# Spreading the deferred work of the attention loop: a separate queue for the row-maximum turns, and at most one deferred piece at each of two points per step

A Trainium2 kernel in raw Bass, reviewed for correctness before it was run.

## The reference

~~~python
import numpy as np
import jax
import jax.numpy as jnp
def _softmax(x, axis=-1):
    return jax.nn.softmax(x, axis=axis)
def _gelu(x):
    return jax.nn.gelu(x, approximate=True)
def _silu(x):
    return jax.nn.silu(x)
def _sigmoid(x):
    return jax.nn.sigmoid(x)
def _layernorm(x, axis=-1, eps=1e-05):
    m = jnp.mean(x, axis=axis, keepdims=True)
    v = jnp.var(x, axis=axis, keepdims=True)
    return (x - m) / jnp.sqrt(v + eps)
def _scatter_add(tgt, idx, src, axis=0):
    return tgt.at[idx].add(src)
def _segment_sum(src, seg, n):
    return jax.ops.segment_sum(src, seg, n)
kernel_name = 'mk_adaln_d2_jaxref_r8_c4432d'
def setup_inputs(seed: int=0):
    np.random.seed(seed)
    _w = jnp.asarray
    def _L0_attn_setup():
        import jax, jax.numpy as jnp
        import numpy as np
        INDIM = 128
        NHEADS = 16
        DK = INDIM // NHEADS
        DV = INDIM // NHEADS
        B, S = (4, 256)
        key = jax.random.key(seed)
        ks = jax.random.split(key, 5)
        x = jax.random.normal(ks[0], (B, S, INDIM), dtype=jnp.float32)
        std_qk = np.sqrt(2.0 / (INDIM + DK)).astype(np.float32)
        std_v = np.sqrt(2.0 / (INDIM + DV)).astype(np.float32)
        Wq = jax.random.normal(ks[1], (NHEADS * DK, INDIM), dtype=jnp.float32) * std_qk
        Wk = jax.random.normal(ks[2], (NHEADS * DK, INDIM), dtype=jnp.float32) * std_qk
        Wv = jax.random.normal(ks[3], (NHEADS * DV, INDIM), dtype=jnp.float32) * std_v
        std_o = np.sqrt(2.0 / (NHEADS * DV + INDIM)).astype(np.float32)
        Wo = jax.random.normal(ks[4], (INDIM, NHEADS * DV), dtype=jnp.float32) * std_o
        bq = jnp.zeros((NHEADS * DK,), jnp.float32)
        bk = jnp.zeros((NHEADS * DK,), jnp.float32)
        bv = jnp.zeros((NHEADS * DV,), jnp.float32)
        bo = jnp.zeros((INDIM,), jnp.float32)
        return {'x': x, 'Wq': Wq, 'bq': bq, 'Wk': Wk, 'bk': bk, 'Wv': Wv, 'bv': bv, 'Wo': Wo, 'bo': bo}
    _L0_attn_in = _L0_attn_setup()
    def _L0_ffn_setup():
        import jax, jax.numpy as jnp
        import numpy as np
        B, S, H = (2, 256, 128)
        N, F, SF, K = (16, 128, 512, 1)
        key = jax.random.key(seed)
        ks = jax.random.split(key, 7)
        std = 0.02
        return {'hidden_states': jax.random.normal(ks[0], (B, S, H), dtype=jnp.float32), 'router_w': jax.random.normal(ks[1], (N, H), dtype=jnp.float32) * std, 'gate_up_proj': jax.random.normal(ks[2], (N, H, 2 * F), dtype=jnp.float32) * std, 'down_proj': jax.random.normal(ks[3], (N, F, H), dtype=jnp.float32) * std, 'shared_gate_w': jax.random.normal(ks[4], (SF, H), dtype=jnp.float32) * std, 'shared_up_w': jax.random.normal(ks[5], (SF, H), dtype=jnp.float32) * std, 'shared_down_w': jax.random.normal(ks[6], (H, SF), dtype=jnp.float32) * std}
    _L0_ffn_in = _L0_ffn_setup()
    _L0_c = _w((lambda *s: np.random.randn(*s).astype(np.float32) * 0.05)(1, 128))
    _L0_wmod = _w((lambda *s: np.random.randn(*s).astype(np.float32) * 0.05)(128, 6 * 128) * 128 ** (-0.5))
    def _L1_attn_setup():
        import jax, jax.numpy as jnp
        import numpy as np
        B, T, C = (4, 256, 128)
        NQ, D = (8, C // 8)
        key = jax.random.key(seed)
        ks = jax.random.split(key, 6)
        s = 0.02
        return {'x': jax.random.normal(ks[0], (B, T, C), dtype=jnp.float32), 'Wk': jax.random.normal(ks[1], (C, D), dtype=jnp.float32) * s, 'Wv': jax.random.normal(ks[2], (C, D), dtype=jnp.float32) * s, 'Wq': jax.random.normal(ks[3], (NQ, C, D), dtype=jnp.float32) * s, 'Wp': jax.random.normal(ks[4], (NQ * D, C), dtype=jnp.float32) * s, 'bp': jnp.zeros((C,), dtype=jnp.float32)}
    _L1_attn_in = _L1_attn_setup()
    def _L1_ffn_setup():
        import jax, jax.numpy as jnp
        import numpy as np
        DIM = 128
        def _reference_tuple_inner(x, W_r, W_k, W_v, mu_r, mu_k):
            B, T, C = x.shape
            x_prev = jnp.concatenate([jnp.zeros((B, 1, C), x.dtype), x[:, :-1, :]], axis=1)
            xr = mu_r * x + (1.0 - mu_r) * x_prev
            xk = mu_k * x + (1.0 - mu_k) * x_prev
            r = jax.nn.sigmoid(jnp.einsum('btc,dc->btd', xr, W_r))
            k = jnp.einsum('btc,dc->btd', xk, W_k)
            k_act = jnp.square(jax.nn.relu(k))
            out = r * jnp.einsum('btc,dc->btd', k_act, W_v)
            new_state = x[:, -1, :]
            return (out, new_state)
        key = jax.random.key(seed)
        ks = jax.random.split(key, 6)
        B, T, C = (8, 256, DIM)
        x = jax.random.normal(ks[0], (B, T, C), dtype=jnp.float32)
        s = 1.0 / np.sqrt(C)
        W_r = jax.random.uniform(ks[1], (C, C), jnp.float32, -s, s)
        W_k = jax.random.uniform(ks[2], (C, C), jnp.float32, -s, s)
        W_v = jax.random.uniform(ks[3], (C, C), jnp.float32, -s, s)
        mu_r = jax.random.uniform(ks[4], (C,), jnp.float32)
        mu_k = jax.random.uniform(ks[5], (C,), jnp.float32)
        return {'x': x, 'W_r': W_r, 'W_k': W_k, 'W_v': W_v, 'mu_r': mu_r, 'mu_k': mu_k}
    _L1_ffn_in = _L1_ffn_setup()
    _L1_c = _w((lambda *s: np.random.randn(*s).astype(np.float32) * 0.05)(1, 128))
    _L1_wmod = _w((lambda *s: np.random.randn(*s).astype(np.float32) * 0.05)(128, 6 * 128) * 128 ** (-0.5))
    _d = {'L0_attn_x': _L0_attn_in['x'], 'L0_attn_Wq': _L0_attn_in['Wq'], 'L0_attn_bq': _L0_attn_in['bq'], 'L0_attn_Wk': _L0_attn_in['Wk'], 'L0_attn_bk': _L0_attn_in['bk'], 'L0_attn_Wv': _L0_attn_in['Wv'], 'L0_attn_bv': _L0_attn_in['bv'], 'L0_attn_Wo': _L0_attn_in['Wo'], 'L0_attn_bo': _L0_attn_in['bo'], 'L0_ffn_router_w': _L0_ffn_in['router_w'], 'L0_ffn_gate_up_proj': _L0_ffn_in['gate_up_proj'], 'L0_ffn_down_proj': _L0_ffn_in['down_proj'], 'L0_ffn_shared_gate_w': _L0_ffn_in['shared_gate_w'], 'L0_ffn_shared_up_w': _L0_ffn_in['shared_up_w'], 'L0_ffn_shared_down_w': _L0_ffn_in['shared_down_w'], 'L0_c': _L0_c, 'L0_wmod': _L0_wmod, 'L1_attn_Wk': _L1_attn_in['Wk'], 'L1_attn_Wv': _L1_attn_in['Wv'], 'L1_attn_Wq': _L1_attn_in['Wq'], 'L1_attn_Wp': _L1_attn_in['Wp'], 'L1_attn_bp': _L1_attn_in['bp'], 'L1_ffn_W_r': _L1_ffn_in['W_r'], 'L1_ffn_W_k': _L1_ffn_in['W_k'], 'L1_ffn_W_v': _L1_ffn_in['W_v'], 'L1_ffn_mu_r': _L1_ffn_in['mu_r'], 'L1_ffn_mu_k': _L1_ffn_in['mu_k'], 'L1_c': _L1_c, 'L1_wmod': _L1_wmod}
    _x0 = _d['L0_attn_x']
    _d['L0_attn_x'] = jax.random.normal(jax.random.fold_in(jax.random.key(seed), 1), (1, 2048, 128), dtype=_x0.dtype)
    del _x0
    return _d
def reference(L0_attn_x, L0_attn_Wq, L0_attn_bq, L0_attn_Wk, L0_attn_bk, L0_attn_Wv, L0_attn_bv, L0_attn_Wo, L0_attn_bo, L0_ffn_router_w, L0_ffn_gate_up_proj, L0_ffn_down_proj, L0_ffn_shared_gate_w, L0_ffn_shared_up_w, L0_ffn_shared_down_w, L0_c, L0_wmod, L1_attn_Wk, L1_attn_Wv, L1_attn_Wq, L1_attn_Wp, L1_attn_bp, L1_ffn_W_r, L1_ffn_W_k, L1_ffn_W_v, L1_ffn_mu_r, L1_ffn_mu_k, L1_c, L1_wmod):
    def _L0_attn_ref(x, Wq, bq, Wk, bk, Wv, bv, Wo, bo):
        import jax, jax.numpy as jnp
        import numpy as np
        INDIM = 128
        NHEADS = 16
        DK = INDIM // NHEADS
        DV = INDIM // NHEADS
        B, S = (4, 256)
        b, s, _ = x.shape
        q = (x @ Wq.T + bq).reshape(b, s, NHEADS, DK)
        k = (x @ Wk.T + bk).reshape(b, s, NHEADS, DK)
        v = (x @ Wv.T + bv).reshape(b, s, NHEADS, DV)
        w = jnp.einsum('bshd,bzhd->bhsz', q, k)
        w = w / jnp.sqrt(jnp.float32(DV))
        w = jax.nn.softmax(w, axis=-1)
        vw = jnp.einsum('bhsz,bzhd->bshd', w, v)
        vw = vw.reshape(b, s, NHEADS * DV)
        out = vw @ Wo.T + bo
        return out
    def _L0_ffn_ref(hidden_states, router_w, gate_up_proj, down_proj, shared_gate_w, shared_up_w, shared_down_w):
        import jax, jax.numpy as jnp
        import numpy as np
        B, S, H = (2, 256, 128)
        N, F, SF, K = (16, 128, 512, 1)
        b, s, h = hidden_states.shape
        hidden = hidden_states.reshape(-1, h)
        t = hidden.shape[0]
        logits = hidden @ router_w.T
        top_vals, top_idx = jax.lax.top_k(logits, K)
        scores = jnp.full_like(logits, -jnp.inf)
        scores = scores.at[jnp.arange(t)[:, None], top_idx].set(top_vals)
        scores = jax.nn.sigmoid(scores.astype(jnp.float32)).astype(hidden.dtype)
        routed_in = hidden[None, :, :] * scores.T[:, :, None]
        gate_up = jnp.einsum('nth,nhf->ntf', routed_in, gate_up_proj)
        gate, up = jnp.split(gate_up, 2, axis=-1)
        routed_out = jnp.einsum('ntf,nfh->nth', up * jax.nn.silu(gate), down_proj)
        expert_sum = routed_out.sum(axis=0)
        shared = jax.nn.silu(hidden @ shared_gate_w.T) * (hidden @ shared_up_w.T) @ shared_down_w.T
        return (shared + expert_sum).reshape(b, s, h)
    def _L1_attn_ref(x, Wk, Wv, Wq, Wp, bp):
        import jax, jax.numpy as jnp
        import numpy as np
        B, T, C = (4, 256, 128)
        NQ, D = (8, C // 8)
        b, t, c = x.shape
        scale = c ** (-0.5)
        k = x @ Wk
        v = x @ Wv
        q = jnp.einsum('btc,qcd->bqtd', x, Wq)
        wei = jnp.einsum('bqtd,bsd->bqts', q, k) * scale
        causal = jnp.tril(jnp.ones((t, t), dtype=bool))
        wei = jnp.where(causal, wei, -jnp.inf)
        wei = jax.nn.softmax(wei, axis=-1)
        out = jnp.einsum('bqts,bsd->btqd', wei, v)
        out = out.reshape(b, t, -1)
        return out @ Wp + bp
    def _L1_ffn_ref(x, W_r, W_k, W_v, mu_r, mu_k):
        import jax, jax.numpy as jnp
        import numpy as np
        DIM = 128
        def _reference_tuple_inner(x, W_r, W_k, W_v, mu_r, mu_k):
            B, T, C = x.shape
            x_prev = jnp.concatenate([jnp.zeros((B, 1, C), x.dtype), x[:, :-1, :]], axis=1)
            xr = mu_r * x + (1.0 - mu_r) * x_prev
            xk = mu_k * x + (1.0 - mu_k) * x_prev
            r = jax.nn.sigmoid(jnp.einsum('btc,dc->btd', xr, W_r))
            k = jnp.einsum('btc,dc->btd', xk, W_k)
            k_act = jnp.square(jax.nn.relu(k))
            out = r * jnp.einsum('btc,dc->btd', k_act, W_v)
            new_state = x[:, -1, :]
            return (out, new_state)
        return _reference_tuple_inner(x, W_r, W_k, W_v, mu_r, mu_k)[0]
    x = L0_attn_x
    mod = (_silu(L0_c) @ L0_wmod).reshape(L0_c.shape[0], 6, 1, -1)
    sa, ca, ga, sb, cb, gb = (mod[:, 0], mod[:, 1], mod[:, 2], mod[:, 3], mod[:, 4], mod[:, 5])
    ga = (2 * (ga >= 0) - 1) * jnp.maximum(jnp.abs(ga), 0.25)
    gb = (2 * (gb >= 0) - 1) * jnp.maximum(jnp.abs(gb), 0.25)
    h = _layernorm(x, axis=-1) * (1 + ca) + sa
    x = x + ga * _L0_attn_ref(h, L0_attn_Wq, L0_attn_bq, L0_attn_Wk, L0_attn_bk, L0_attn_Wv, L0_attn_bv, L0_attn_Wo, L0_attn_bo)
    h = _layernorm(x, axis=-1) * (1 + cb) + sb
    x = x + gb * _L0_ffn_ref(h, L0_ffn_router_w, L0_ffn_gate_up_proj, L0_ffn_down_proj, L0_ffn_shared_gate_w, L0_ffn_shared_up_w, L0_ffn_shared_down_w)
    mod = (_silu(L1_c) @ L1_wmod).reshape(L1_c.shape[0], 6, 1, -1)
    sa, ca, ga, sb, cb, gb = (mod[:, 0], mod[:, 1], mod[:, 2], mod[:, 3], mod[:, 4], mod[:, 5])
    ga = (2 * (ga >= 0) - 1) * jnp.maximum(jnp.abs(ga), 0.25)
    gb = (2 * (gb >= 0) - 1) * jnp.maximum(jnp.abs(gb), 0.25)
    h = _layernorm(x, axis=-1) * (1 + ca) + sa
    x = x + ga * _L1_attn_ref(h, L1_attn_Wk, L1_attn_Wv, L1_attn_Wq, L1_attn_Wp, L1_attn_bp)
    h = _layernorm(x, axis=-1) * (1 + cb) + sb
    x = x + gb * _L1_ffn_ref(h, L1_ffn_W_r, L1_ffn_W_k, L1_ffn_W_v, L1_ffn_mu_r, L1_ffn_mu_k)
    return x
_drawn_inputs = setup_inputs
def setup_inputs(seed=0):
    import zlib
    import numpy as np
    out = dict(_drawn_inputs(seed))
    spreads = {'L0_attn_bq': (0.0, 0.8),
     'L0_attn_bk': (0.0, 2.0),
     'L0_attn_bv': (0.0, 0.344),
     'L0_attn_bo': (0.0, 0.325),
     'L1_attn_bp': (0.0, 1.227)}
    factors = {'L0_ffn_router_w': 8.0,
     'L0_ffn_gate_up_proj': 8.0,
     'L0_ffn_down_proj': 8.0,
     'L0_ffn_shared_gate_w': 8.0,
     'L0_ffn_shared_up_w': 8.0,
     'L0_ffn_shared_down_w': 8.0,
     'L1_attn_Wk': 8.0,
     'L1_attn_Wv': 8.0,
     'L1_attn_Wq': 8.0,
     'L1_attn_Wp': 8.0,
     'L1_ffn_W_r': 8.0,
     'L1_ffn_W_k': 2.967,
     'L1_ffn_W_v': 2.759,
     'L1_ffn_mu_r': 8.0,
     'L1_ffn_mu_k': 4.663}
    for name, (base, spread) in spreads.items():
        noise = np.random.default_rng([zlib.crc32(name.encode()), seed]).standard_normal(out[name].shape)
        drawn = base * np.exp(spread * noise) if base else spread * noise
        out[name] = jnp.asarray(drawn.astype(out[name].dtype))
    for name, factor in factors.items():
        out[name] = (out[name] * factor).astype(out[name].dtype)
    return out
~~~

## The kernel before

This version passed the check below.

Parts that the change does not touch are left out, as marked.

~~~python
import concourse.bass as bass
from concourse import mybir
from contextlib import ExitStack
F32 = mybir.dt.float32
BF16 = mybir.dt.bfloat16
ALU = mybir.AluOpType
ACT = mybir.ActivationFunctionType
AX = mybir.AxisListType
S = 2048
NC_ = 4
CH = 512
EPS = 1e-5
NEG = -1e30
LEAD = 5
NT = 31
PW = 129
U32 = mybir.dt.uint32
I32 = mybir.dt.int32
def adaln_two_layers(nc, A, out):
    ctx = ExitStack()
    with ctx:
        def sb(name, shape, dt=F32):
            return ctx.enter_context(nc.sbuf_tensor(name, shape, dt))
        def pb(name, shape):
            return ctx.enter_context(nc.psum_tensor(name, shape, F32))
        queues = {"pe": [], "dv": [], "ac": [], "po": [], "sp": []}
        sems, counts = {}, {}
        def sem(name):
            if name not in sems:
                sems[name] = ctx.enter_context(nc.semaphore(name))
                counts[name] = 0
            return sems[name]
        def add(eng, fn, sig=None, after=(), by=1):
            tok = None
            if sig is not None:
                sem(sig)
                counts[sig] += by
                tok = (sig, counts[sig])
            queues[eng].append((fn, sig, by, [t for t in after if t is not None]))
            return tok
        def dma(dst, src, sig, after=(), eng="sp"):
            return add(eng, lambda e: e.dma_start(dst, src), sig, after, by=16)
        def run(name, e):
            seen = {}
            for fn, sig, by, after in queues[name]:
                for s, v in after:
                    if seen.get(s, 0) < v:
                        e.wait_ge(sems[s], v)
                        seen[s] = v
                ins = fn(e)
                if sig is not None:
                    ins.then_inc(sems[sig], by)
        Qs = sb("Qs", [128, 16, 2 * CH], BF16)
# ... lines 54 to 60 left out
        PT = [sb(f"PT{i}", [128, 1024]) for i in range(4)]
# ... lines 62 to 87 left out
        XP = sb("XP", [128, 16, PW])
        OH = sb("OH", [128, 16, 16])
# ... lines 90 to 92 left out
        LT = sb("LT", [128, 16, 16])
# ... lines 94 to 121 left out
        sorted_x = nc.dram_tensor("sorted_x", [NT * 128, PW], F32).ap()
        sorted_y = nc.dram_tensor("sorted_y", [NT * 128, 128], F32).ap()
        scratch = {n: nc.dram_tensor(f"rows_{n}", [6, 16 if n == "k1" else 128, S], BF16).ap() for n in ("q", "k", "q1", "k1")}
# ... lines 125 to 134 left out
        lwa = dma(wm_sb[0][:, 0:256], A["L0_wmod"][:, 0:256], "ld_wa", eng="ac")
        lx.append(dma(xs[:, 4:8, :], xd[:, 4:8, :], "ld_x1"))
        for dst, src in ((wkT, A["L0_attn_Wk"]), (wqT, A["L0_attn_Wq"])):
            l0 = dma(dst[:, :], src, "ld_w0")
# ... lines 139 to 199 left out
        def mod_columns(items, ready):
# ... lines 201 to 205 left out
            for i in range(2):
                ks = [k for i_, k in items if i_ == i]
                if not ks:
                    continue
                o = 4 * i + ks[0]
                t = add("dv", lambda e, i=i, o=o, ks=ks: e.tensor_copy(mc[:, i, ks[0]:ks[-1] + 1], Mb[:, o:o + len(ks)]), "dv_set", [tm])
                t = add("dv", lambda e, i=i, ks=ks: e.tensor_scalar(mc[:, i, ks[0] + 1:ks[-1] + 1:2], mc[:, i, ks[0] + 1:ks[-1] + 1:2],
                                                                    1.0, None, ALU.add), "dv_set", [t])
                free["M"] = t
                for k in ks:
                    tmc[i, k] = t
        def gates():
# ... lines 218 to 236 left out
        def ln_a(c, x_ready, xt=None):
            own = xt is None
            xh_free = xh_tok[c % 2] if own else t_zx
            if xt is None:
                xt = lambda t: xh[:, t % 8, :]
            for t_ in range(4 * c, 4 * c + 4):
# ... lines 243 to 255 left out
        def ln_b(c, layer, second, bank, bkey, hT_free):
            d, xt, own = ln_tok[c]
            k = 2 if second else 0
            for j in range(4):
                p = add("pe", lambda e, j=j: e.transpose(bank[:, 128 * j:128 * j + 128], xt(4 * c + j), idf[:, :]),
# ... lines 261 to 270 left out
        split_state = {"n": 0, "wr": [[] for _ in range(5)]}
        def split(bank, bkey, ready, rows, bias, scale, place, sub="po", defer=False):
            n = split_state["n"]
            split_state["n"] += 1
            s = n if n < 3 else 3 + n % 2
            prev = split_state["wr"][s]
            f = (qf[0:rows, n % 2, :], (PT[0][:, 0:CH], PT[0][:, CH:], Os[:, 0, :])[n % 3][0:rows])[n < 3]
            parts = (q3[0:rows, n % 2, :, :],
                     PT[1 + n % 3][0:rows, 0:768].bitcast(BF16).rearrange("p (s n) -> p s n", s=3))[n < 3]
            if bias is None:
                a = add("ac", lambda e: e.activation(f, bank[0:rows, :], ACT.Copy, scale=scale), "ac_sp", [ready] + prev)
            else:
                a = add("ac", lambda e: e.activation(f, bank[0:rows, :], ACT.Identity, bias=bias, scale=scale), "ac_sp",
                        [ready, tbq] + prev)
# ... lines 285 to 288 left out
            def rest():
# ... lines 290 to 293 left out
                return split_state["wr"][s]
            return rest if defer else rest()
        RUNS = {"q": ((0, 3, 0), (3, 2, 1), (5, 1, 2)), "k": ((0, 3, 0), (3, 2, 0), (5, 1, 0))}
        def store_rows(kind, scr, parts, sig, tok):
            rows, _, n = parts.shape
            for j, k, p0 in RUNS[kind]:
                src = parts[:, p0:p0 + k, :] if kind == "k" else parts[:, p0:p0 + 1, :].to_broadcast([rows, k, n])
                t = dma(scr[j:j + k].rearrange("s p n -> p s n"), src, sig, [tok])
            return t
        t_q, t_k, t_v, hts = [], [], [], []
        def slab0(which, c, parts, tok):
            cols = slice(CH * c, CH * c + CH) if which == "k" else slice(CH * (c % 2), CH * (c % 2) + CH)
            scr = scratch[which][:, :, CH * c:CH * c + CH]
            tw = store_rows(which, scr, parts, f"sw{which}{c}", tok)
            def load():
                for par in range(2):
                    slab = Ks[48 * par:48 * par + 48, :, cols] if which == "k" else Qs[48 * par:48 * par + 48, par:16:2, cols]
                    done = dma(slab, scr.rearrange("j (d two h) n -> two (j d) h n", two=2, h=8)[par], f"sl{which}{c}",
                               [tw] + ([t_qz[c % 2]] + q_free.get(c, []) if which == "q" else []))
                (t_k if which == "k" else t_q).append(done)
            loads.append(load)
            return [tw]
        loads = []
        def load_slabs(keep=0):
            while len(loads) > keep:
                loads.pop(0)()
        q_free = {}
        def project_k(c, bank, key):
            p = add("pe", lambda e: e.matmul(bank[:, :], wkT[:, :], hc(c), start=True, stop=True), "pe_pr", [hts[c][0], free[key], l0])
            rest = split(bank, key, p, 128, bk[:, :], 1.0, lambda parts, g: slab0("k", c, parts, g), "dv", defer=True)
            return rest
        def project_q(c, bank=Mb, key="M", sub="po", defer=False):
            p = add("pe", lambda e: e.matmul(bank[:, :], wqT[:, :], hc(c), start=True, stop=True), "pe_pr", [hts[c][0], free[key], l0])
            rest = split(bank, key, p, 128, bqs[:, :], 8.0 ** -0.5, lambda parts, g: slab0("q", c, parts, g), sub, defer=True)
            if defer:
                return rest
            rest()
            load_slabs()
        def project_v(c):
            bank, key = ((Ob, "O"), (Mb, "M"))[c % 2]
            for j in range(4):
                p = add("pe", lambda e, j=j: e.matmul(bank[:, 128 * j:128 * j + 128], hc(c, 128 * j, 128 * j + 128), wvT[:, :],
                                                      start=True, stop=True), "pe_pr", [free[key], hts[c][0], lv])
            for j in range(4):
                t = add("dv", lambda e, j=j: e.tensor_tensor(
                    Va[:, 4 * c + j, :, 0:8], bank[:, 128 * j:128 * j + 128].rearrange("p (h d) -> p h d", d=8),
                    bvB[:, :].rearrange("p (h d) -> p h d", d=8), ALU.add), "dv_v", [p, t_va[c], lv])
            free[key] = t
            t_v.append(t)
        def turn0(c):
            hts.append(ln_b(c, 0, False, At[c % 2][:, 0:CH], f"A{c % 2}", None))
        def output_bias0(c):
            return add("po", lambda e: e.tensor_tensor(xs[:, 4 * c:4 * c + 4, :], xs[:, 4 * c:4 * c + 4, :],
                       boB[:, :].unsqueeze(1).to_broadcast([128, 4, 128]), ALU.add), "po_xb", [hts[c][1], R["dn"]])
        def attention(L, units, smm, stmm, vmm, width, dcols, d_ready, shift_dst, wout, t_wout, x_ready, s_ready, st_ready,
                      before=(), hooks=(), on_chunk=None):
            nU = len(units)
            steps = [(u, kt) for u in range(nU) for kt in range(width(u, None))]
            stiles = []
            for u in range(nU):
                stiles += [(u,) + x for x in smm(u, None)]
            n_of = [width(u, None) for u in range(nU)]
            state = {"si": 0, "b": 2, "hook": None}
            now = [-2]
            later = {}
            shift = [None] * nU
            x_done = {}
            def at(step, fn):
                later.setdefault(step, []).append(fn)
            def emit_s(J):
                i = state["si"]
                if i >= len(stiles):
                    return
                state["si"] += 1
                u, qt, h4, kb, mms = stiles[i]
                state["b"] = (state["b"] + 1) % 3
                if state["b"] == 2 and J >= 0 and (state["hook"] == now[0] or any(k <= now[0] + 1 for k in later)):
                    state["b"] = 0
                key, bank = (("S0", Sb[0]), ("S1", Sb[1]), ("M", Mb))[state["b"]]
                for m, (o, lt, rh, start, stop) in enumerate(mms):
                    p = add("pe", lambda e, o=o, lt=lt, rh=rh, start=start, stop=stop: e.matmul(
                        bank[:, o[0]:o[1]], lt, rh, start=start, stop=stop, skip_group_check=not start),
                        f"at_S", [free[key]] + (s_ready(u, kb) if m == 0 else []))
                n = max(o[1] for o, *_ in mms)
                t_mx = free[key] = add("dv", lambda e: e.tensor_reduce(mx[:, u, 4 * qt + h4, kb:kb + 1], bank[:, 0:n], AX.X, ALU.max),
                               f"at_mx", [p])
                last = i + 1 == len(stiles) or stiles[i + 1][0] != u
                if last:
                    nk = max(x[3] for x in stiles if x[0] == u) + 1
                    a = add("dv", lambda e: e.tensor_reduce(nm[:, u, :], mx[:, u, :, 0:nk], AX.X, ALU.max, negate=True),
                            f"at_nm", [t_mx])
                    nv = nm[:, u, :]
                    rv = nr[:, u, :]
                    z = n3[:, u, :, :, :].rearrange("p q h s -> p (q h) s")
                    a = add("po", lambda e: e.tensor_copy(z[:, :, 0], nv), f"at_n3", [a])
                    a = add("po", lambda e: e.tensor_tensor(rv, nv, z[:, :, 0], ALU.subtract), f"at_n3", [a])
                    a = add("po", lambda e: e.tensor_copy(z[:, :, 1], rv), f"at_n3", [a])
                    t_n3 = add("po", lambda e: e.tensor_tensor(z[:, :, 2], rv, z[:, :, 1], ALU.subtract), f"at_n3", [a])
                    def turn():
                        Mh = Mb[:, :].bitcast(BF16)
                        for qt_ in range(4):
                            p = add("pe", lambda e, qt_=qt_: e.transpose(Mh[0:12, 128 * qt_:128 * qt_ + 128],
                                    n3[:, u, qt_, :, :].rearrange("p h s -> p (h s)"), idb[:, :]),
                                    f"at_mT", [t_n3, free["M"], t_idb])
                        a = add("ac", lambda e: e.activation(nrow[:, u % 2, :], Mh[0:12, 0:CH], ACT.Copy), f"at_nr",
                                [p, shift[u - 2] if u >= 2 else shift0[u % 2]])
                        free["M"] = a
                        for h4_ in range(4):
                            shift[u] = dma(shift_dst(u, h4_), nrow[3 * h4_:3 * h4_ + 3, u % 2, :], f"at_sh{u % 4}", [a])
                    at(J + 2, turn)
            shift0 = attention.shift_last
            pv_tok = {}
            ex_tok = {}
            def emit_st(j, pair):
                u, kt = steps[j]
                lo, mms = stmm(u, kt, pair)
                for m, (o, lt, rh, start, stop) in enumerate(mms):
                    p = add("pe", lambda e, o=o, lt=lt, rh=rh, start=start, stop=stop: e.matmul(
                        At[pair][:, o[0]:o[1]], lt, rh, start=start, stop=stop, skip_group_check=not start),
                        f"at_T", [free[f"A{pair}"], shift[u]] + (st_ready(u) if m == 0 else []))
                slot = (2 * j + pair) % 4
                ai = At[pair][:, :].rearrange("p (i n) -> p i n", i=2)[:, :, lo:CH]
                ao = PT[slot][:, :].rearrange("p (i n) -> p i n", i=2)[:, :, lo:CH]
                t = add("ac", lambda e: e.activation(ao, ai, ACT.Exp), f"at_ex", [p, pv_tok.get((j - 2, pair))])
                free[f"A{pair}"] = t
                ex_tok[(j, pair)] = t
            def emit_pv(j, pair):
                if j < 0:
                    return
                u, kt = steps[j]
                lo = width(u, kt)
                slot = (2 * j + pair) % 4
                for i in range(2):
                    g = 2 * pair + i
                    p = add("pe", lambda e, g=g, i=i: e.matmul(Ob[32 * g:32 * g + 32, lo:CH], vmm(u, kt, g),
                            PT[slot][:, CH * i + lo:CH * i + CH], start=(kt == 0), stop=True,
                            skip_group_check=(kt > 0), tile_position=(0, 32 * g)), f"at_pv", [ex_tok[(j, pair)], free["O"], d_ready(u, kt)])
                pv_tok[(j, pair)] = p
                if kt == n_of[u] - 1 and pair == 1:
                    finish(u, j, p)
            def finish(u, j, p):
                c, quad = units[u]
                p_last = p
                prev = os_tok[u % 2]
                o = add("ac", lambda e: e.activation(Os[:, u % 2, :], Ob[:, :], ACT.Copy), f"at_os", [p, prev])
                free["O"] = o
                def turn():
                    for qt in range(4):
                        p = add("pe", lambda e, qt=qt: e.transpose(Mb[:, 128 * qt:128 * qt + 128],
                                Os[:, u % 2, 128 * qt:128 * qt + 128], idf[:, :]), f"at_oT", [o, free["M"]])
                    os_tok[u % 2] = p
                    Mq = Mb[:, :].rearrange("p (x w) -> p x w", w=32)
                    r = add("dv", lambda e: e.reciprocal(rl[:, u, :], Mq[:, :, dcols]), f"at_rl", [p])
                    nq = 128 // (4 * dcols)
                    for qt in range(4):
                        w = add("dv", lambda e, qt=qt: e.tensor_tensor(
                            vw[:, c % 2, qt, 4 * dcols * quad:4 * dcols * quad + 4 * dcols].rearrange("p (g d) -> p g d", d=dcols),
                            Mq[:, 4 * qt:4 * qt + 4, 0:dcols],
                            rl[:, u, 4 * qt:4 * qt + 4].unsqueeze(2).to_broadcast([128, 4, dcols]), ALU.mult),
                            f"at_vw", [r, vw_tok[c % 2]])
                    free["M"] = w
                    if quad == nq - 1:
                        def back():
                            for qt in range(4):
                                p = add("pe", lambda e, qt=qt: e.transpose(Mb[:, 128 * qt:128 * qt + 128],
                                        vw[:, c % 2, qt, :], idf[:, :]), f"at_wT", [w, free["M"]])
                            vw_tok[c % 2] = p
                            a = add("ac", lambda e: e.activation(vwT[:, c % 2, :], Mb[:, :], ACT.Copy), f"at_wc",
                                    [p, y_tok[c % 2]])
                            free["M"] = a
                            at(now[0] + 1, lambda: project(a))
                        def project(a):
                            for qt in range(4):
                                p = add("pe", lambda e, qt=qt: e.matmul(Mb[:, 128 * qt:128 * qt + 128],
                                        vwT[:, c % 2, 128 * qt:128 * qt + 128], wout[:, :], start=True, stop=True),
                                        f"at_y", [a, R[t_wout], free["M"]])
                            y_tok[c % 2] = p
                            xv = xs[:, 4 * c:4 * c + 4, :]
                            x = add("dv", lambda e: e.tensor_tensor(xv, xv, Mb[:, :].rearrange("p (t n) -> p t n", t=4), ALU.add),
                                    f"at_x", [p, ("po_xb", counts["po_xb"])])
                            free["M"] = x
                            x_done[c] = x
                            if on_chunk:
                                on_chunk(c, x, p_last, at, now[0])
                        at(now[0] + 1, back)
                at(now[0] + 2, turn)
            os_tok, vw_tok, y_tok = attention.os_tok, attention.vw_tok, attention.y_tok
            for J0, fn in hooks:
                at(J0, fn)
            def do_later():
                while True:
                    ks = [k for k in later if k <= now[0]]
                    if not ks:
                        break
                    for k in sorted(ks):
                        state["hook"] = now[0]
                        for fn in later.pop(k):
                            fn()
            starts = [sum(n_of[:u]) for u in range(nU)]
            of_unit = [len([1 for x in stiles if x[0] == u]) for u in range(nU)]
            def due(j):
                return sum(n for n, s0_ in zip(of_unit, starts) if s0_ - LEAD <= j)
            for J in range(len(steps) + 1):
                now[0] = J
                if J == 0:
                    first = len([1 for x in stiles if x[0] == 0])
                    for fn in before:
                        if callable(fn):
                            fn()
                        else:
                            for _ in range(fn):
                                emit_s(-2)
                    while state["si"] < first:
                        emit_s(-2)
                k = 0
                for j2 in range(J, len(steps)):
                    k = max(k, -(-(due(j2) - state["si"]) // (j2 - J + 1)))
                do_later()
                order = (1, 3, 0, 4, 2)
                parts = [k // 5 + (1 if order.index(i) < k % 5 else 0) for i in range(5)]
                def s_part(i):
                    for _ in range(parts[i]):
                        emit_s(J)
                s_part(0)
                if J < len(steps):
                    emit_st(J, 0)
                s_part(1)
                emit_pv(J - 1, 0)
                s_part(2)
                emit_pv(J - 1, 1)
                s_part(3)
                if J < len(steps):
                    emit_st(J, 1)
                s_part(4)
            while later:
                now[0] += 1
                do_later()
            attention.shift_last = [shift[nU - 2], shift[nU - 1]] if nU % 2 == 0 else [shift[nU - 1], shift[nU - 2]]
            attention.last_pv = pv_tok[(len(steps) - 1, 1)]
            attention.last_ex = [free["A0"], free["A1"]]
            return x_done
        attention.shift_last = [None, None]
        attention.os_tok, attention.vw_tok, attention.y_tok = [None, None], [None, None], [None, None]
        units0 = [(c, q) for c in range(4) for q in range(4)]
        def s0(u, _):
            c, quad = units0[u]
            r = []
            order = [(qt, kb) for kb in range(4) for qt in range(4)] if u == 0 else [(qt, kb) for qt in range(4) for kb in range(4)]
            for qt, kb in order:
                for h4 in range(4):
                    hd = 4 * quad + h4
                    q0 = CH * (c % 2) + 128 * qt
                    r.append((qt, h4, kb, [((0, CH), Qs[0:96, hd, q0:q0 + 128], Ks[0:96, hd // 2, CH * kb:CH * kb + CH], True, True)]))
            return r
        def st0(u, kt, pair):
            c, quad = units0[u]
            q0 = CH * (c % 2)
            return 0, [((CH * i, CH * i + CH), Ks[0:99, (4 * quad + 2 * pair + i) // 2, 128 * kt:128 * kt + 128],
                        Qs[0:99, 4 * quad + 2 * pair + i, q0:q0 + CH], True, True) for i in range(2)]
        def sh0(u, h4):
            c, quad = units0[u]
            return Qs[96:99, 4 * quad + h4, CH * (c % 2):CH * (c % 2) + CH]
        R = {}
        def route(c, bank, key):
            ts = slice(4 * c, 4 * c + 4)
            R[c] = ln_b(c, 0, True, bank[:, :], key, hts[c][0])
            for j in range(4):
                p = add("pe", lambda e, j=j: e.matmul(bank[:, 16 * j:16 * j + 16], hc(c, 128 * j, 128 * j + 128), rwT[:, :],
                                                      start=True, stop=True), "ff_lg", [R[c][0], free[key], l1])
            a = add("dv", lambda e: e.tensor_copy(lg, bank[:, 0:64].rearrange("p (t n) -> p t n", t=4)), "ff_r", [p])
            free[key] = a
            b4 = lambda v: v.to_broadcast([128, 4, 16])
            a = add("dv", lambda e: e.tensor_reduce(lm[:, ts], lg, AX.X, ALU.max), "ff_r", [a])
            a = add("dv", lambda e: e.tensor_tensor(eq, lg, b4(lm[:, ts].unsqueeze(2)), ALU.is_equal), "ff_r", [a])
            a = add("dv", lambda e: e.tensor_tensor(wv_, eq, b4(desc[:, :].unsqueeze(1)), ALU.mult), "ff_r", [a, R["desc"]])
            a = add("dv", lambda e: e.tensor_reduce(wm[:, :], wv_, AX.X, ALU.max), "ff_r", [a])
            a = add("dv", lambda e: e.tensor_tensor(OH[:, ts, :], wv_, b4(wm[:, :].unsqueeze(2)), ALU.is_equal), "ff_r", [a])
            R["oh"] = add("dv", lambda e: e.tensor_copy(OHb[:, ts, :], OH[:, ts, :]), "ff_r", [a])
        def next_q(c, x, p, at, now):
            if c + 2 < 4:
                q_free[c + 2] = [p]
                at(now + 1, lambda: project_q(c + 2))
            if c < 3:
                at(now + 3, lambda: ln_a(c, x, lambda t: XP[:, t, 0:128]))
                at(now + 6, lambda: ln_n(c))
                at(now + 8, lambda: route(c, Mb, "M"))
        ams = [PT[2][:, 0:CH], PT[2][:, CH:], PT[3][:, 0:CH], PT[3][:, CH:]]
        bsg, bt = (PT[i][:, :].rearrange("p (k n) -> p k n", k=2) for i in range(2))
        am_free, bt_tok, bsg_tok = [None] * 4, [None, None], [None, None]
        hfree, xd1, pend = {}, {}, []
        def shared_up(c, bl):
            k, s = bl % 2, bl % 4
            pvs = ("at_pv", counts["at_pv"])
            G, U = At[k][:, 0:CH], At[k][:, CH:]
            for W, O_ in ((sgT, G), (suT, U)):
                p = add("pe", lambda e, W=W, O_=O_: e.matmul(O_, W[:, 128 * bl:128 * bl + 128], hc(c), start=True, stop=True),
# ... lines 590 to 597 left out
        def shared_down(c, bl, s, tok):
            bank, key = ((Ob, "O"), (Sb[1], "S1"))[c % 2]
            for j in range(4):
                p = add("pe", lambda e, j=j: e.matmul(bank[:, 128 * j:128 * j + 128], ams[s][:, 128 * j:128 * j + 128], sdT[:, bl, :],
                        start=(bl == 0 and j == 0), stop=True, skip_group_check=not (bl == 0 and j == 0)), "ff_y",
                        [tok, free[key], R["dn"]])
            am_free[s] = p
# ... lines 605 to 609 left out
        def shared_block(c, bl):
            pend.append((c, bl) + shared_up(c, bl))
            if len(pend) > 2:
                shared_down(*pend.pop(0))
        def shared_flush():
            while pend:
                shared_down(*pend.pop(0))
        tcs = mod_silu()
        ln_a(0, lx[0])
# ... lines 619 to 645 left out
        for c in range(1, 4):
            t_va.append(add("po", lambda e, c=c: e.memset(Va[:, 4 * c:4 * c + 4, :, :], 1.0), "c4"))
        t_idb = add("po", lambda e: e.tensor_copy(idb[:, :], idf[:, :]), "c1", [t_id])
        t_k1 = add("po", lambda e: e.memset(Ks[96:128, :, :].bitcast(U32), 0x3F803F80), "c4", [t_idb])
        t_qz.append(add("po", lambda e: e.memset(Qs[:, :, CH:2 * CH].bitcast(F32), 0.0), "c4", [t_k1]))
        for c in range(4):
            project_v(c)
# ... lines 653 to 667 left out
        xd0 = attention(0, units0, s0, st0, lambda u, kt, g: Va[:, kt, 4 * units0[u][1] + g, :],
                        lambda u, kt: 16 if kt is None else 0, 8, lambda u, kt: t_v[kt // 4], sh0, woT, "wo", None,
                        lambda u, kb: [t_k[kb], t_q[units0[u][0]]],
                        lambda u: [t_k1, t_q[units0[u][0]]],
# ... lines 672 to 684 left out
        for t in range(15):
            p = add("pe", lambda e, t=t: e.matmul(Mb[:, 16 * t + 16:256].rearrange("p (t n) -> p t n", n=16), onesb[:, :],
                    OHb[:, t:t + 1, :].to_broadcast([128, 15 - t, 16]), start=False, stop=True, skip_group_check=True), "ff_rk")
        for t in range(16):
            p = add("pe", lambda e, t=t: e.matmul(Sb[0][:, 0:16], onesb[:, :], OHb[:, t, :], start=(t == 0), stop=(t == 15)),
# ... lines 690 to 720 left out
        a = add("dv", lambda e: e.tensor_reduce(ef, cm2, AX.X, ALU.add), "ff_p", [a])
        a = add("dv", lambda e: e.tensor_scalar(ef, ef, 15.0, 128.0, ALU.min, ALU.mult), "ff_p", [a])
        a = add("dv", lambda e: e.tensor_scalar(ef, ef, itf[:, 32:33], None, ALU.add), "ff_p", [a])
        t_idx = add("dv", lambda e: e.tensor_copy(idxu[:, :], ef), "ff_p", [a])
# ... lines 725 to 728 left out
        XS = Vf[:, 0:NT * PW].rearrange("p (i n) -> p i n", i=NT)
        NW = 16
# ... lines 731 to 734 left out
        YS = Kf[:, 0:NT * 128].rearrange("p (i n) -> p i n", i=NT)
# ... lines 736 to 743 left out
        for b_ in range(0, NT, 4):
            e_ = min(b_ + 4, NT)
            t = dma(XS[:, b_:e_, :], sorted_x.rearrange("(i p) n -> p i n", p=128)[:, b_:e_, :], f"xs{b_}", [t_sx, pv0])
            for i in range(b_, e_):
# ... lines 748 to 776 left out
        def st_y(i):
# ... lines 778 to 782 left out
            bf["y"][k] = y
            if i % 4 == 3 or i == NT - 1:
                b_ = i // 4 * 4
                R["yd"] = dma(sorted_y.rearrange("(i p) n -> p i n", p=128)[:, b_:i + 1, :], YS[:, b_:i + 1, :], "yd", [y])
            if i + NW < NT:
                fetch_w(i + NW)
        for i in range(NT + 6):
            if i < NT:
                st_t1(i)
            for lag, fn in ((2, st_gu), (4, st_t2), (6, st_y)):
                if 0 <= i - lag < NT:
                    fn(i - lag)
        free["A0"], free["A1"] = bf["t1"][(NT - 1) % 2], bf["gu"][(NT - 1) % 2]
        free["S0"], free["S1"] = bf["t2"]
# ... lines 797 to 809 left out
        F = {"down": hfree}
        t_q1, t_kk, t_v1s, h1 = [], [], [], []
        def setup1a(c, bank, key):
            h1.append(ln_b(c, 1, False, bank, key, F["down"][c]))
            add("po", lambda e: e.tensor_tensor(xs[:, 4 * c:4 * c + 4, :], xs[:, 4 * c:4 * c + 4, :],
                bpB[:, :].unsqueeze(1).to_broadcast([128, 4, 128]), ALU.add), "po_xb", [h1[c][1]])
        def setup1b(c, bank, key, sub="po", bank2=None, key2=None, defer=False):
            if bank2 is None:
                bank2, key2 = bank, key
            h = h1[c][0]
            cols = slice(CH * c, CH * c + CH)
            def place_k(parts, g):
                scr = scratch["k1"][:, :, cols]
                tw = store_rows("k", scr, parts, f"k1w{c}", g)
                loads.append(lambda: t_kk.append(dma(Ks[0:96, 7, cols], scr.rearrange("j d n -> (j d) n"), f"k1{c}", [tw, pv0])))
                return [tw]
            def place_q(parts, g):
                scr = scratch["q1"][:, :, cols]
                tw = store_rows("q", scr, parts, f"q1w{c}", g)
                loads.append(lambda: t_q1.append(dma(Q1[0:96, :, cols], scr.rearrange("j (d h) n -> (j d) h n", h=8), f"q1{c}", [tw, pv0])))
                return [tw]
            p = add("pe", lambda e: e.matmul(bank[0:16, :], wk1[:, :], hc(c), start=True, stop=True), "pe_p1", [h, free[key]])
# ... lines 832 to 837 left out
            def rest():
# ... lines 839 to 842 left out
                free[key] = t = add("dv", lambda e: e.tensor_copy(V1[:, 4 * c:4 * c + 4, 0:16],
                                    bank[:, :].rearrange("p (t n) -> p t n", t=4)[:, :, 0:16]), "dv_v", [p, R["v1"]])
                t_v1s.append(t)
            return rest if defer else rest()
        units1 = [(c, q) for c in range(4) for q in range(2)]
        def s1(u, _):
            c, quad = units1[u]
            r = []
            for qt in range(4):
                for kb in range(c + 1):
                    for h4 in range(4):
                        qap = Q1[0:96, 4 * quad + h4, CH * c + 128 * qt:CH * c + 128 * qt + 128]
                        n = CH if kb < c else 128 * (qt + 1)
                        m = [((0, n), qap, Ks[0:96, 7, CH * kb:CH * kb + n], True, True)]
                        if kb == c:
                            m.append(((n - 128, n), idb[:, :], mq[:, :], False, True))
                        r.append((qt, h4, kb, m))
            return r
        def st1(u, kt, pair):
# ... lines 862 to 865 left out
            for i in range(2):
                hd = 4 * quad + 2 * pair + i
                r.append(((CH * i + lo, CH * i + CH), Ks[0:99, 7, 128 * kt:128 * kt + 128],
                          Q1[0:99, hd, CH * c + lo:CH * c + CH], True, True))
                if diag:
                    r.append(((CH * i + lo, CH * i + lo + 128), idb[:, :], mk[:, :], False, True))
            return lo, r
        def width1(u, kt):
            c = units1[u][0]
            if kt is None:
                return 4 * (c + 1)
            return max(0, 128 * (kt - 4 * c))
        mixed = {}
        mt = Vf[:, 3072:3072 + 10 * CH].rearrange("p (a n) -> p a n", n=CH)
        def mix_start(c, x, p, at, now):
            s = 5 * (c % 2)
            xr, xk, kr, sr, vv = (mt[:, s + i, :] for i in range(5))
# ... lines 883 to 905 left out
            def a3():
# ... lines 907 to 915 left out
                mixed["out"] = dma(out.rearrange("a (t p) n -> p (a t) n", p=128)[:, 4 * c:4 * c + 4, :], xv, "st_out", [a])
            for k, fn in ((1, lambda: ln_a(c, x)), (4, lambda: ln_n(c)), (6, a0), (7, a1), (9, a1b), (10, a2), (12, a3)):
                at(now + k, fn)
        gather(0)
        gather(1)
# ... lines 921 to 943 left out
        t_out = mixed["out"]
        queues["sp"].append((None, None, 0, [t_out]))
        block = ctx.enter_context(nc.Block())
        @block.sync
        def _(e):
            tail = queues["sp"].pop()
            run("sp", e)
            for s, v in tail[3]:
# ... lines 952 to 964 left out
_TURNED = ('L0_attn_Wq', 'L0_attn_Wk', 'L0_attn_Wv', 'L0_attn_Wo', 'L0_ffn_router_w', 'L0_ffn_shared_gate_w',
           'L0_ffn_shared_up_w', 'L0_ffn_shared_down_w', 'L1_ffn_W_r', 'L1_ffn_W_k', 'L1_ffn_W_v')
def kernel(**inputs):
# ... lines 968 to 970 left out
    from concourse.bass_utils import run_bass_kernel_spmd as _run
    nc = _bacc.Bacc("TRN2", target_bir_lowering=False, num_devices=1)
    arrays, args = {}, {}
    given = {name: _np.asarray(inputs[name]) for name in inputs}
    given['L0_ffn_experts'] = _np.concatenate([given.pop('L0_ffn_gate_up_proj').reshape(2048, 256),
                                               given.pop('L0_ffn_down_proj').reshape(2048, 128)], axis=1)
    for name in given:
        a = given[name]
        if name in ('L0_attn_Wq', 'L0_attn_Wk', 'L0_attn_bq', 'L0_attn_bk'):
            a = a.reshape(8, 2, 8, -1).transpose(2, 1, 0, 3).reshape(a.shape)
        if name == 'L1_attn_Wq':
            a = a.transpose(1, 2, 0)
        a = _np.ascontiguousarray(a.T if name in _TURNED else a)
        arrays[f"in_{name}"] = a
        args[name] = nc.dram_tensor(f"in_{name}", a.shape, _mybir.dt.from_np(a.dtype), kind="ExternalInput").ap()
    o = nc.dram_tensor("out_0", (1, 2048, 128), _mybir.dt.float32, kind="ExternalOutput").ap()
# ... lines 987 to 990 left out
~~~

## The change

Deferred pieces (output transposes, projections, layer norms, routing, the feed-forward mix) used to be emitted in one burst at the start of a step, which put a long run of foreign matmuls in front of the attention matmuls. The change emits at most one piece per call and adds a second call after the first pair of transposed scores, so that the pieces spread over the steps. The transposes that produce the softmax shift go to their own `urgent` list, which is always served first, and an assertion checks that a unit's shift exists before its scores are emitted. The drain after the last step still runs everything that is due.

~~~diff
--- before.py
+++ after.py
@@ -355,8 +355,9 @@
             n_of = [width(u, None) for u in range(nU)]
             state = {"si": 0, "b": 2, "hook": None}
             now = [-2]
             later = {}
+            urgent = []
             shift = [None] * nU
             x_done = {}
             def at(step, fn):
                 later.setdefault(step, []).append(fn)
@@ -366,9 +367,9 @@
                     return
                 state["si"] += 1
                 u, qt, h4, kb, mms = stiles[i]
                 state["b"] = (state["b"] + 1) % 3
-                if state["b"] == 2 and J >= 0 and (state["hook"] == now[0] or any(k <= now[0] + 1 for k in later)):
+                if state["b"] == 2 and J >= 0 and (state["hook"] == now[0] or any(k <= now[0] + 1 for k in later) or (urgent and urgent[0][0] <= now[0] + 1)):
                     state["b"] = 0
                 key, bank = (("S0", Sb[0]), ("S1", Sb[1]), ("M", Mb))[state["b"]]
                 for m, (o, lt, rh, start, stop) in enumerate(mms):
                     p = add("pe", lambda e, o=o, lt=lt, rh=rh, start=start, stop=stop: e.matmul(
@@ -399,14 +400,15 @@
                                 [p, shift[u - 2] if u >= 2 else shift0[u % 2]])
                         free["M"] = a
                         for h4_ in range(4):
                             shift[u] = dma(shift_dst(u, h4_), nrow[3 * h4_:3 * h4_ + 3, u % 2, :], f"at_sh{u % 4}", [a])
-                    at(J + 2, turn)
+                    urgent.append((J + 2, turn))
             shift0 = attention.shift_last
             pv_tok = {}
             ex_tok = {}
             def emit_st(j, pair):
                 u, kt = steps[j]
+                assert shift[u] is not None
                 lo, mms = stmm(u, kt, pair)
                 for m, (o, lt, rh, start, stop) in enumerate(mms):
                     p = add("pe", lambda e, o=o, lt=lt, rh=rh, start=start, stop=stop: e.matmul(
                         At[pair][:, o[0]:o[1]], lt, rh, start=start, stop=stop, skip_group_check=not start),
@@ -479,17 +481,24 @@
                 at(now[0] + 2, turn)
             os_tok, vw_tok, y_tok = attention.os_tok, attention.vw_tok, attention.y_tok
             for J0, fn in hooks:
                 at(J0, fn)
-            def do_later():
+            def do_later(one=True):
                 while True:
                     ks = [k for k in later if k <= now[0]]
-                    if not ks:
+                    if urgent and urgent[0][0] <= now[0]:
+                        fn = urgent.pop(0)[1]
+                    elif ks:
+                        k = min(ks)
+                        fn = later[k].pop(0)
+                        if not later[k]:
+                            later.pop(k)
+                    else:
                         break
-                    for k in sorted(ks):
-                        state["hook"] = now[0]
-                        for fn in later.pop(k):
-                            fn()
+                    state["hook"] = now[0]
+                    fn()
+                    if one:
+                        break
             starts = [sum(n_of[:u]) for u in range(nU)]
             of_unit = [len([1 for x in stiles if x[0] == u]) for u in range(nU)]
             def due(j):
                 return sum(n for n, s0_ in zip(of_unit, starts) if s0_ - LEAD <= j)
@@ -516,8 +525,9 @@
                         emit_s(J)
                 s_part(0)
                 if J < len(steps):
                     emit_st(J, 0)
+                do_later()
                 s_part(1)
                 emit_pv(J - 1, 0)
                 s_part(2)
                 emit_pv(J - 1, 1)
@@ -526,9 +536,9 @@
                     emit_st(J, 1)
                 s_part(4)
             while later:
                 now[0] += 1
-                do_later()
+                do_later(False)
             attention.shift_last = [shift[nU - 2], shift[nU - 1]] if nU % 2 == 0 else [shift[nU - 1], shift[nU - 2]]
             attention.last_pv = pv_tok[(len(steps) - 1, 1)]
             attention.last_ex = [free["A0"], free["A1"]]
             return x_done
~~~

## The check

The check is the build for the chip, then a run in the instruction-level simulator with its race detector on. The run must end, and the outputs must be finite and agree with the reference within bounds. The ways it can end:

A. it passes
B. a data race: two accesses to the same memory (SBUF, PSUM or DRAM) that nothing orders, a PSUM bank conflict among them
C. a semaphore race: a wait that different increments can meet, or an increment or clear that is not ordered with a wait and can change what the wait sees
D. deadlock or hang: instructions wait on each other for ever, whether the build finds the cycle, the simulator stops, or the run times out
E. NaN or inf turns up in an output or on the way
F. wrong values: finite, but they differ from the reference by more than the check allows
G. a read of memory that was never written or still holds another tile's data, or an access out of bounds
H. the build refuses the kernel: no space, an operand or instruction that the hardware rules do not allow, or a check of the builder such as low-precision accumulation
I. the chip stops the program with an error

## The review, before the run

The change alters only emission order. Arithmetic, access patterns, semaphore names and increments stay as they were. The question is which token or list lookup depended on a deferred piece running at an exact step.

**Deadlock.** Every wait is a token returned by an earlier `add`, or a snapshot such as `("po_xb", counts["po_xb"])`. Each instruction therefore waits only on instructions emitted before it, and each engine runs in emission order. No new order can make a cycle. Safe.

**Shift rows.** `shift[u]` is read at emission, and `None` would be dropped from the wait list without notice.
- Unit 0 is emitted with J = -2, so its turn is due at 0. The first `do_later()` of step 0, which precedes `emit_st(0, 0)`, takes urgent work first.
- Later units finish their S tiles by `starts[u] - LEAD`, or by step 0 where that is negative, so the turn is due by `starts[u] - 3`, or by step 2.
- The tightest case is layer 1, unit 1: start 4, all 16 tiles at step 0, turn at 2.
- No two turns fall due together, so each runs on its old step. The new assertion covers the rest.
- `nrow[:, u % 2]` still waits `shift[u - 2]`, and FIFO order guarantees that token exists.
- `at_sh{u%4}` is next used by unit u+4, whose transposes follow unit u's wait on PE. Counts cannot be met early.

**PSUM bank M.** Each visible piece reads `free["M"]` when it runs and leaves its last reader there. S tiles on M do the same. The enlarged test in `emit_s` only chooses a bank, so a different choice cannot cause a conflict.

**A0/A1, O and PT.** `emit_st` and `emit_pv` are emitted whole, so the new call falls inside neither; the sum in `Ob` runs over all `kt` of a unit and spanned the old call too. A piece using `At` would pick up the new `free["A0"]`. PT slots still wait `pv_tok.get((j - 2, pair))`.

**Os reuse.** `prev = os_tok[u % 2]` is stale if the output turn of u-2 slips past `finish(u)`. In layer 0 the turn is due 2 steps after the finish, and the same slot returns 32 steps later. In layer 1 `finish(0)` is at step 4, its turn at 6, and `finish(2)` at 16. Ten steps give twenty calls. Safe.

**vw, vwT.** Parity is by chunk, and the next chunk of the same parity finishes dozens of steps later. Safe.

**Order among ordinary pieces.** `min(ks)` and `pop(0)` keep the old order by step, then insertion. Only chains scheduled from `now[0]` can move later against fixed hooks.
- `ln_a(0)` of the mix comes at 13 or later, after chunk 2's setup, so `xh` parity holds.
- `route(c)` still follows `project_q(c)`, so `hT` is not overwritten early.
- Mix chains for chunks 0 and 2 share `mt` but start about 40 steps apart.

**Lists indexed at emission.** `t_q[2]` is appended near step 69 and needed near 108. Layer 1 is tighter. From step 4 about five S tiles go out per step, so unit 4 starts near step 10 and needs chunk 2's `t_q1` and `t_kk`. Steps 0 to 9 offer twenty calls. Three go to urgent turns and one to the output turn of unit 0, which leaves about sixteen for one chunk's setup. This is enough unless the hidden hooks sit right at the deadline.

**Drain.** `do_later(False)` runs all due work. Every urgent entry has already run by then, so `while later` loses nothing. `mixed["out"]` is still chunk 3's store, whose count covers all four.

**dict handling.** An empty `later[k]` is removed before `fn()` runs, so a piece that adds work at the same key is safe.

The place that deserves the least trust is the layer-1 hook list, which is not shown. A late setup piece would raise an index error at build, or leave an order between engines that nothing enforces.

Chances: A 0.83, B 0.06, C 0.01, D 0.02, E 0.01, F 0.03, G 0.01, H 0.03, I 0.00.

Forecast: A

## The result

The version passed the check.

## An earlier try

An earlier version of this change produced NaN or inf:

~~~text
NonfiniteError: Qs has 4 nan elements, 0.007891414141414142%
~~~

From that version to this one:

~~~diff
--- before.py
+++ after.py
@@ -350,30 +350,31 @@
             nU = len(units)
             steps = [(u, kt) for u in range(nU) for kt in range(width(u, None))]
             stiles = []
             for u in range(nU):
                 stiles += [(u,) + x for x in smm(u, None)]
             n_of = [width(u, None) for u in range(nU)]
             state = {"si": 0, "b": 2, "hook": None}
             now = [-2]
             later = {}
+            urgent = []
             shift = [None] * nU
             x_done = {}
             def at(step, fn):
                 later.setdefault(step, []).append(fn)
             def emit_s(J):
                 i = state["si"]
                 if i >= len(stiles):
                     return
                 state["si"] += 1
                 u, qt, h4, kb, mms = stiles[i]
                 state["b"] = (state["b"] + 1) % 3
-                if state["b"] == 2 and J >= 0 and (state["hook"] == now[0] or any(k <= now[0] + 1 for k in later)):
+                if state["b"] == 2 and J >= 0 and (state["hook"] == now[0] or any(k <= now[0] + 1 for k in later) or (urgent and urgent[0][0] <= now[0] + 1)):
                     state["b"] = 0
                 key, bank = (("S0", Sb[0]), ("S1", Sb[1]), ("M", Mb))[state["b"]]
                 for m, (o, lt, rh, start, stop) in enumerate(mms):
                     p = add("pe", lambda e, o=o, lt=lt, rh=rh, start=start, stop=stop: e.matmul(
                         bank[:, o[0]:o[1]], lt, rh, start=start, stop=stop, skip_group_check=not start),
                         f"at_S", [free[key]] + (s_ready(u, kb) if m == 0 else []))
                 n = max(o[1] for o, *_ in mms)
                 t_mx = free[key] = add("dv", lambda e: e.tensor_reduce(mx[:, u, 4 * qt + h4, kb:kb + 1], bank[:, 0:n], AX.X, ALU.max),
                                f"at_mx", [p])
@@ -394,24 +395,25 @@
                         for qt_ in range(4):
                             p = add("pe", lambda e, qt_=qt_: e.transpose(Mh[0:12, 128 * qt_:128 * qt_ + 128],
                                     n3[:, u, qt_, :, :].rearrange("p h s -> p (h s)"), idb[:, :]),
                                     f"at_mT", [t_n3, free["M"], t_idb])
                         a = add("ac", lambda e: e.activation(nrow[:, u % 2, :], Mh[0:12, 0:CH], ACT.Copy), f"at_nr",
                                 [p, shift[u - 2] if u >= 2 else shift0[u % 2]])
                         free["M"] = a
                         for h4_ in range(4):
                             shift[u] = dma(shift_dst(u, h4_), nrow[3 * h4_:3 * h4_ + 3, u % 2, :], f"at_sh{u % 4}", [a])
-                    at(J + 2, turn)
+                    urgent.append((J + 2, turn))
             shift0 = attention.shift_last
             pv_tok = {}
             ex_tok = {}
             def emit_st(j, pair):
                 u, kt = steps[j]
+                assert shift[u] is not None
                 lo, mms = stmm(u, kt, pair)
                 for m, (o, lt, rh, start, stop) in enumerate(mms):
                     p = add("pe", lambda e, o=o, lt=lt, rh=rh, start=start, stop=stop: e.matmul(
                         At[pair][:, o[0]:o[1]], lt, rh, start=start, stop=stop, skip_group_check=not start),
                         f"at_T", [free[f"A{pair}"], shift[u]] + (st_ready(u) if m == 0 else []))
                 slot = (2 * j + pair) % 4
                 ai = At[pair][:, :].rearrange("p (i n) -> p i n", i=2)[:, :, lo:CH]
                 ao = PT[slot][:, :].rearrange("p (i n) -> p i n", i=2)[:, :, lo:CH]
                 t = add("ac", lambda e: e.activation(ao, ai, ACT.Exp), f"at_ex", [p, pv_tok.get((j - 2, pair))])
@@ -477,24 +479,27 @@
                                 on_chunk(c, x, p_last, at, now[0])
                         at(now[0] + 1, back)
                 at(now[0] + 2, turn)
             os_tok, vw_tok, y_tok = attention.os_tok, attention.vw_tok, attention.y_tok
             for J0, fn in hooks:
                 at(J0, fn)
             def do_later(one=True):
                 while True:
                     ks = [k for k in later if k <= now[0]]
-                    if not ks:
+                    if urgent and urgent[0][0] <= now[0]:
+                        fn = urgent.pop(0)[1]
+                    elif ks:
+                        k = min(ks)
+                        fn = later[k].pop(0)
+                        if not later[k]:
+                            later.pop(k)
+                    else:
                         break
-                    k = min(ks)
-                    fn = later[k].pop(0)
-                    if not later[k]:
-                        later.pop(k)
                     state["hook"] = now[0]
                     fn()
                     if one:
                         break
             starts = [sum(n_of[:u]) for u in range(nU)]
             of_unit = [len([1 for x in stiles if x[0] == u]) for u in range(nU)]
             def due(j):
                 return sum(n for n, s0_ in zip(of_unit, starts) if s0_ - LEAD <= j)
             for J in range(len(steps) + 1):
~~~

## Which parts matter

Each of these was run through the same check:

- the change without its part at lines 370 to 370 (from `if state["b"] == 2 and J >= 0 and (state["hook"] == now[0] or any(k <=`) of the kernel before: passed the check
- the change without its part at lines 403 to 403 (from `at(J + 2, turn)`) of the kernel before: was refused by the build ("AssertionError:  /   line 997, in kernel: adaln_two_layers(nc, args, o) /   line 946, in adaln_two_layers: attention(1, units1, s1, st1, lambda u, kt, g: V1[:, kt, :], width1, 16, lambda u, kt: t_v1s[kt // 4],")

## Why

Apart from the assertion, what changed is the order and time at which pieces are emitted, and with it the bank that an S tile may take. So the risk lies in Python state that a later emission reads, above all `shift[u]`.

**The shift rows.** `emit_st` waits on `[free[f"A{pair}"], shift[u]]`, and `add` keeps only `[t for t in after if t is not None]`. If `shift[u]` is still `None`, the wait vanishes silently and the matmul reads rows 96 to 98 before the DMA has filled them.

In the kernel before, every due piece ran in one burst, so a turn could not slip. With at most one ordinary piece per call it can. Layer 1, unit 1 shows how small the slack is. Unless the hidden `before` list emits them all sooner, the last of its 16 S tiles is emitted at step 0, its turn falls due at step 2, and its first scores come at step 4. That leaves two calls at step 2, two at step 3 and one at the top of step 4, five in all.

The `urgent` list removes the competition: `if urgent and urgent[0][0] <= now[0]` is tested before `elif ks`. At step 0 the first `do_later()` precedes `emit_st(0, 0)`, so unit 0's turn is also in time.

**What the runs decide.** With `at(J + 2, turn)` kept, the build stopped with an AssertionError under `attention(1, units1, ...`. In that run `urgent` is always empty, so it behaves as the earlier try plus the assertion. Layer 0's call finished first. The printed trace stops at the call of `attention`; that the assertion is the new one in `emit_st`, so that layer 1 reached a unit with no shift, is inferred.

Without the assertion, the earlier try ran and gave `Qs has 4 nan elements, 0.007891414141414142%`. Four at that percentage means 50,688 elements, which is 99 × 512, the size of the moving operand of a transposed-score matmul with its three shift rows. That matches a read of those rows with no wait on the shift DMA.

**The shift chain itself.** A turn waits `shift[u - 2]` before it rewrites `nrow[:, u % 2, :]`. `urgent` is served first in, first out, so that entry exists by then. Four DMAs add 64 to `at_sh{u % 4}`, and the token kept is the last count, so the wait needs all four.

**Bank M.** The visible pieces take `free["M"]` when they run and store their last reader there. The enlarged condition in `emit_s` only steers S tiles away from bank M. The run without it passed, so correctness does not rest on it.

**The drain.** `while later` does not test `urgent`. No turn is lost, because each unit's scores pass `assert shift[u] is not None` before the drain starts.

**The dictionary.** An empty `later[k]` is removed before `fn()` runs. Without that removal `later[k].pop(0)` would meet an empty list and fail at build (not run).

**Not settled.** Which unit of layer 1 tripped the assertion is not shown, since the hook list is left out. What rows 96 to 98 held in the earlier try is not shown either, nor is the line that would place `Q1` inside `Qs`. No run leaves out the second `do_later()` or changes the drain. That ordinary pieces, such as chunk 2's layer-1 setup, always run in time is shown for this hook list only, by the pass.

## On a chip

The pass says nothing about whether spreading the pieces shortens the run, and no timing is shown. The ordering rests on the kernel's own waits and on the order of each engine's queue. For the shift rows the wait is for the full 64 that a unit's four DMAs add, which agrees with the Trainium skill's page "DMA: Bandwidth & Descriptors", where only the full increment means that the data has landed; a chip run is not shown.

## The review in hindsight

The forecast was right. The deciding step was to note that a `None` shift "would be dropped from the wait list without notice", and then to count when each turn falls due and show that `urgent` is served first. The run without the `urgent` line stopped with an AssertionError that fits this place, and the earlier try's NaN fits it too. The statement that the bank choice in `emit_s` cannot cause a conflict is supported by one run, in which the condition was left as before.

One sentence needs care: "Only chains scheduled from `now[0]` can move later against fixed hooks." It holds for the order of ordinary pieces among themselves. Against `emit_s`, `emit_st` and `emit_pv`, which keep their steps, any ordinary piece can slip behind a backlog, those registered at a fixed step included. The run with `at(J + 2, turn)` shows it, since there a turn registered for a fixed step came too late. The review's count of calls for chunk 2's setup looked at this second kind of slip, and it named the layer-1 hook list as the least trusted place.

## What to carry to other kernels

When a scheduler that ran all due work is changed to run a limited amount per call, list every piece that a later emission depends on, and count the calls between its due step and its first use. Pieces with a hard deadline can be given a queue of their own that is served first; check whether several of them can fall due together. Where the wait list discards missing tokens, assert that the token exists wherever the wait is needed: here the same mistake was NaN in the simulator without the assertion and a refusal at build with it.
